# A change to a kernel

A Trainium2 kernel in raw Bass. Each change is traced through the code before it is run; then its result is given, and at the end why.

## The inputs

The reference program's inputs, by name, type and shape:

~~~text
L0_attn_hidden_state: float32 [2, 512, 256]
L0_attn_ln_w: float32 [256]
L0_attn_ln_b: float32 [256]
L0_attn_Wk: float32 [256, 256]
L0_attn_Wv: float32 [256, 256]
L0_attn_Wr: float32 [256, 256]
L0_attn_Wo: float32 [256, 256]
L0_attn_mix_k: float32 [256]
L0_attn_mix_v: float32 [256]
L0_attn_mix_r: float32 [256]
L0_attn_time_decay: float32 [256]
L0_attn_current_token_weight: float32 [256]
L0_ffn_router_w: float32 [256, 16]
L0_ffn_router_b: float32 [16]
L0_ffn_expert_w: float32 [256, 256]
L0_ffn_expert_b: float32 [256]
L1_attn_Wq: float32 [256, 256]
L1_attn_Wk: float32 [256, 256]
L1_attn_Wv: float32 [256, 256]
L1_attn_Wb: float32 [256, 16]
L1_attn_Wo: float32 [256, 256]
L1_attn_conv_q: float32 [4]
L1_attn_conv_k: float32 [4]
L1_attn_conv_v: float32 [4]
L1_attn_onorm_w: float32 [16]
L1_ffn_w12: float32 [8, 256, 256]
L1_ffn_w3: float32 [8, 256, 128]
L1_ffn_router_w: float32 [8, 256]
L1_ffn_expert_bias: float32 [8]
L1_ffn_sw1: float32 [1024, 256]
L1_ffn_sw2: float32 [1024, 256]
L1_ffn_sw3: float32 [256, 1024]
~~~

## The kernel

This version passes the check below. Parts that the changes do not touch are left out, as marked.

~~~python
from contextlib import ExitStack
import concourse.bass as bass
from concourse import mybir
F32 = mybir.dt.float32
F32R = mybir.dt.float32r
U32 = mybir.dt.uint32
ALU = mybir.AluOpType
ACT = mybir.ActivationFunctionType
AX_X = mybir.AxisListType.X
P = 128
B, T, D = 2, 512, 256
N = B * T
NT = N // P
TB = T // P
C = D // P
LN_EPS = 1e-5
class Core:
# ... lines 18 to 21 left out
    def weights(self, ins):
# ... lines 23 to 43 left out
        for n, name in enumerate("qkv"):
# ... lines 45 to 65 left out
    def late_weights(self, ins):
# ... lines 67 to 83 left out
        self.ffn_loads = [
# ... lines 85 to 88 left out
            (self.w3, ins["L1_ffn_w3"].rearrange("e (c p) h -> p e c h", p=P)),
            (self.router[:], ins["L1_ffn_router_w"]),
# ... lines 91 to 97 stand in the diff
        for n in groups:
            if n >= len(banks):
                pe.wait_ge(self.sem("ffn_w_replaced"), n - len(banks) + 1)
            for i, tile in enumerate(self.all_tiles()[n]):
                last = self.nc.tensor.transpose(self.ps[:, banks[n % len(banks)], i * P:(i + 1) * P], tile,
                                                self.ident[:])
            last.then_inc(self.sem("ffn_w_turned"), 1)
    def keep_groups(self, act, groups, banks):
        for n in groups:
            act.wait_ge(self.sem("ffn_w_turned"), n + 1)
            self.nc.scalar.copy(four_tiles(self.all_tiles()[n]), self.ps[:, banks[n % len(banks)], :]
                                .rearrange("p (j i f) -> p j i f", j=2, i=2)).then_inc(self.sem("ffn_w_replaced"), 1)
# ... lines 110 to 118 left out
    def up_tiles(self, k):
        SH, a0, groups = self.SH, 4 * k, []
        for which in range(2):
            for c in range(C):
                cols = slice(c * P, (c + 1) * P)
                if a0 < SH:
                    groups.append([(self.sw1, self.sw2)[which][:, a, cols] for a in range(a0, a0 + 4)])
                else:
                    groups.append([self.w12[:, 2 * (a - SH) + which, cols] for a in range(a0, a0 + 4)])
        return groups
# ... lines 129 to 138 left out
    def masks(self, pool, order):
        g = self.nc.gpsimd
        link = chain(pool, order, self.pool_count)
# ... lines 142 to 172 left out
    def sem(self, name):
        if name not in self.named:
            self.named[name] = self.ctx.enter_context(self.nc.semaphore(name))
        return self.named[name]
    def sem_again(self, name, earlier):
        self.named[name] = self.named[earlier]
        return self.named[name]
# ... lines 180 to 184 left out
    def link(ins):
        count[0] += 1
        ins.then_inc(sem, 1)
        eng.wait_ge(sem, count[0])
# ... lines 189 to 191 left out
class Norm:
    def __init__(self, core, name="ln"):
# ... lines 194 to 200 left out
        self.sem, self.heads = core.sem, 0
# ... lines 202 to 206 left out
    def on_dve(self, dve, link, src, dst, ready=None, order=range(NT), arrived=lambda t: None):
        for t in order:
            arrived(t)
            last = self.tile_stats(src, t)
# ... lines 211 to 214 left out
    def shift_by_mean(self, tiles=slice(0, NT)):
        return self.nc.vector.scalar_tensor_tensor(self.shift[:, tiles], self.mv[:, tiles, 0], -1.0, self.inv[:, tiles],
                                                   ALU.mult, ALU.mult)
    def affine(self, src, dst, t):
        return self.nc.scalar.activation(dst[:, t], src[:, t], ACT.Identity, bias=self.shift[:, t:t + 1],
                                         scale=self.inv[:, t:t + 1])
    def head_on_act(self, act, eps, src, dst, tiles):
# ... lines 222 to 224 left out
        for t in tiles:
            self.affine(src, dst, t).then_inc(self.sem("head_on_act"), 1)
    def head_on_dve(self, dve, link):
        self.inverse_std(dve, link)
        self.shift_by_mean().then_inc(self.sem("head_inverse"), 1)
    def normalize_tile(self, src, dst, t):
        return self.nc.vector.tensor_scalar(dst[:, t, :], src[:, t, :], self.mv[:, t, 0:1], self.inv[:, t:t + 1],
                                            ALU.subtract, ALU.mult)
    def tile_stats(self, src, t):
        return self.nc.vector.bn_stats(self.stats[:, t, :], src[:, t, :])
# ... lines 235 to 238 left out
    def inverse_std(self, dve, link, tiles=slice(0, NT)):
# ... lines 240 to 250 left out
def time_mixing(core, ins):
    nc, sem, norm, x = core.nc, core.sem, core.norm, core.x
    KEY, VALUE, GATE, OUT = range(4)
    with ExitStack() as own:
        def sb(name, shape):
            return own.enter_context(nc.sbuf_tensor(name, shape, F32))
# ... lines 257 to 263 left out
        after_bonus = sb("after_bonus", [P, 2, C])
# ... lines 265 to 269 left out
        xl = sb("xl", [P, NT, D])
# ... lines 271 to 281 left out
        ec = w_nat[:].rearrange("p i c h -> p (i c h)").rearrange("p (c b t) -> p c b t", c=C, b=B)
        ed = xl[:].rearrange("p t d -> p (t d)").rearrange("p (c b t) -> p c b t", c=C, b=B)
# ... lines 284 to 290 stand in the diff
        vec_turned, vec_kept = sem("wkv_vec_turned"), sem("wkv_vec_kept")
        w_turned, w_kept = sem("wkv_w_turned"), sem("wkv_w_kept")
        xl_ready, xl_turned, xs_ready = sem("xl_ready"), sem("xl_turned"), sem("xs_ready")
        mix_ready, proj, k_kept, v_kept, r_kept = (sem("mix_ready"), sem("wkv_proj"), sem("wkv_k_kept"), sem("wkv_v_kept"),
# ... lines 295 to 297 left out
        scan_clipped, scan_exp, after_bonus_ready = sem("scan_clipped"), sem("scan_exp"), sem("after_bonus")
        rest_ready = sem("mix_rest")
        den_ready, den_inverse = sem("den_ready"), sem("den_log_then_inverse")
# ... lines 301 to 311 stand in the diff
                for t in range(0, NT, 2):
                    sp.dma_start(x[:, t:t + 2, :], tiles(hidden)[:, t:t + 2, :]).then_inc(x_in[t // 2], 16)
                for i, name in enumerate(["ln_w", "ln_b", "mix_k", "mix_v", "mix_r", "time_decay",
# ... lines 315 to 317 left out
                for i, name in enumerate(["Wk", "Wv", "Wr", "Wo"]):
# ... lines 319 to 324 left out
            def _(pool):
                made = sem("pool_made")
                nc.gpsimd.memset(core.ident[:], 0.0).then_inc(made, 1)
                pool.wait_ge(made, 1)
                nc.gpsimd.affine_select(out=core.ident[:], in_=core.ident[:], compare_op=ALU.not_equal, fill=1.0,
# ... lines 330 to 335 left out
                nc.gpsimd.memset(num[:, :, :, 0:1], 0.0).then_inc(made, 1)
                nc.gpsimd.memset(den[:, :, :, 0:1], 0.0).then_inc(made, 1)
# ... lines 338 to 345 stand in the diff
                pe.wait_ge(sem("pool_made"), 2)
                pe.wait_ge(vec_in, 7 * 16)
                nc.tensor.transpose(ps[:, 4, 0:7 * C], vec_rows[:], core.ident[0:7 * C, 0:7 * C]).then_inc(vec_turned, 1)
                def turn_weight(i):
                    pe.wait_ge(w_in[i], 16)
                    for h in range(C):
                        for o in range(C):
                            last = nc.tensor.transpose(ps[:, i, h * D + o * P:h * D + (o + 1) * P],
                                                       w_nat[:, i, o, h * P:(h + 1) * P], core.ident[:])
                    last.then_inc(w_turned, 1)
                def turn_rows(b):
                    for c in range(C):
                        for t in range(TB):
                            pe.wait_ge(xl_ready, b * TB + t + 1)
                            last = nc.tensor.transpose(ps[:, 4 + 2 * b + c, t * P:(t + 1) * P],
                                                       xl[:, b * TB + t, c * P:(c + 1) * P], core.ident[:])
# ... lines 362 to 371 left out
                def project(i, b):
                    pe.wait_ge(w_kept, 1 if i == KEY else 4)
                    folded = i == KEY or (i == VALUE and b == 0)
                    if folded:
                        pe.wait_ge(mix_ready, b + 1 if i == KEY else B + 1)
# ... lines 377 to 395 left out
                def add_rows(b):
                    for t in tiles_of[b][::2]:
                        nc.tensor.matmul(ps[:, t // 2, :], core.ident[:], xn[:, t:t + 2, :].rearrange("p t d -> p (t d)"),
                                         start=True, stop=False, skip_group_check=True)
                def project_out(b):
                    pe.wait_ge(rw_ready, b + 1)
                    for t in tiles_of[b]:
# ... lines 403 to 411 left out
                pe.wait_ge(core.f_in, core.f_in_total)
                for b in range(B):
# ... lines 414 to 426 stand in the diff
                def root(n, b):
                    act.wait_ge(var_half, n)
                    a(norm.std[:, half_of[b]], norm.mv[:, half_of[b], 1], ACT.Sqrt, bias=core.ln_eps[:]) \
# ... lines 430 to 474 left out
                def scan_factors(b):
                    act.wait_ge(after_bonus_ready, 1)
                    for c in range(C):
                        act.wait_ge(d_ready, C * b + c + 1)
                        a(ed[:, c, b], diff[:, c, b], ACT.Relu, scale=-1.0, bias=after_bonus[:, 0, c:c + 1]) \
                            .then_inc(scan_clipped, 1)
                        a(ec[:, c, b], diff[:, c, b], ACT.Relu, bias=after_bonus[:, 1, c:c + 1]) \
# ... lines 482 to 509 left out
                    invert(b)
                    gates(b)
                a(warm[:, 5:6], core.ln_eps[:], ACT.Sqrt)
# ... lines 513 to 523 stand in the diff
                V = nc.vector
                link = chain(dve, sem("dve_order"), core.dve_count)
                def stats(src, b):
                    for t in tiles_of[b]:
                        last = norm.tile_stats(src, t)
                    link(last)
                def gather(b):
                    for t in tiles_of[b]:
                        last = V.bn_aggr(norm.mv[:, t, :], norm.stats[:, t, :])
                    last.then_inc(var_half, 1)
                def inverse(dst, n, b):
                    dve.wait_ge(std_half, n)
                    link(V.reciprocal(dst[:, half_of[b]], norm.std[:, half_of[b]]))
                def second_variance(b):
                    own = half_of[b]
# ... lines 539 to 541 left out
                def both_norms(b):
                    own = half_of[b]
                    link(V.tensor_tensor(inv_both[:, own], inv_both[:, own], norm.inv[:, own], ALU.mult))
                    for t in tiles_of[b]:
                        V.tensor_scalar(xl[:, t, :], x[:, t, :], norm.mv[:, t, 0:1], inv_both[:, t:t + 1],
                                        ALU.subtract, ALU.mult).then_inc(xl_ready, 1)
                for t in tiles_of[0]:
# ... lines 549 to 551 left out
                for t in tiles_of[1]:
# ... lines 553 to 565 left out
                def mix_keys(b):
# ... lines 567 to 569 left out
                    last.then_inc(mix_ready, 1)
# ... lines 571 to 577 left out
                last.then_inc(mix_ready, 1)
                dve.wait_ge(decay_exp, 1)
                link(V.tensor_scalar(decay[:], decay[:], -1.0, None, ALU.mult))
                link(V.tensor_tensor(after_bonus[:, 0], vec[:, BONUS, :], decay[:], ALU.add))
                V.tensor_scalar(after_bonus[:, 1], after_bonus[:, 0], -1.0, None, ALU.mult) \
# ... lines 583 to 587 left out
                def weights(b):
# ... lines 589 to 593 left out
                    dve.wait_ge(mix_ready, B)
# ... lines 595 to 621 left out
                def out_stats(tiles_):
                    for t in tiles_:
                        dve.wait_ge(rw_proj, (t // 2 + 1) * 2)
                        last = norm.tile_stats(out_rows, t)
                    link(last)
# ... lines 627 to 634 left out
                gated(0)
                dividend(1)
# ... lines 637 to 658 stand in the diff
        self.outer, self.stage = ExitStack(), ExitStack()
        def place(stack, name, shape, dt=F32):
# ... lines 661 to 669 left out
def expert_choice(core, ins, places):
    nc, sem, norm, x, ps = core.nc, core.sem, core.norm, core.x, core.ps
    after = core.norm_after
    E = 16
    K = N // E
    QUARTERS, HALF, PAD = 4, 2, 32
# ... lines 676 to 682 stand in the diff
        return [(to[:, :, n * D:(n + 1) * D], core.w_qkv[:, n]) for n in range(3)] + [(to[:, :, 3 * D:], core.w_beta)]
    with ExitStack() as own:
        def sb(name, shape):
            return own.enter_context(nc.sbuf_tensor(name, shape, F32))
# ... lines 687 to 723 left out
        exp_in, exp_out, probs_ready = sem("exp_in"), sem("exp_out"), sem("probs_ready")
# ... lines 725 to 727 left out
        bias_made = core.pool_count[0] + 10
        masks_made = bias_made + 1 + QUARTERS
        with nc.Block() as block:
            @block.tensor
            def _(pe):
                def stay_warm(bank, count):
                    for _ in range(count):
                        nc.tensor.transpose(ps[:, bank, 0:P], core.ident[:], core.ident[:])
                stay_warm(LATE_BANKS[1], STAY_WARM[0])
                for b in range(B):
                    pe.wait_ge(xf_ready, (b + 1) * TB // 2)
                    pe.wait_ge(sem("head_on_act"), (b + 1) * TB // 2)
                    for c in range(C):
                        for t in range(TB):
                            last = nc.tensor.transpose(ps[:, 2 * b + c, t * P:(t + 1) * P],
                                                       xf[:, b * TB + t, c * P:(c + 1) * P], core.ident[:])
# ... lines 744 to 751 left out
                def experts(t):
                    for c in range(C):
                        nc.tensor.matmul(z[:, t], xf_t[:, c, t * P:(t + 1) * P], core.w_ec[:, c, 0:D],
                                         start=c == 0, stop=False)
                    nc.tensor.matmul(z[:, t], bias_rows[:], bias_r[:], start=False, stop=True) \
# ... lines 757 to 771 stand in the diff
                pe.wait_ge(ties_counted, 1)
                nc.tensor.matmul(ps[:, PICK_BANK, 0:1], to_quarters[:], wanted[:], start=True, stop=False)
                nc.tensor.matmul(ps[:, PICK_BANK, 0:1], minus_before[:], rank[:, HALF * P - 1:HALF * P],
                                 start=False, stop=True).then_inc(limit_and_g, 1)
                for n, (part, own) in enumerate(((over, core.own_strand), (tied, own_least))):
# ... lines 777 to 783 left out
                core.turn_groups(pe, core.turned_late[BEFORE_PICKS:], LATE_BANKS)
                stay_warm(PROB_BANK, STAY_WARM[1])
            @block.gpsimd
            def _(pool):
                link = chain(pool, sem("masks_order"), core.pool_count)
# ... lines 789 to 802 left out
                link(nc.gpsimd.tensor_copy(to_quarters[:].rearrange("p (q j) -> p q j", q=QUARTERS),
                                           core.ident[0:PAD, 0:PAD].unsqueeze(1).to_broadcast([PAD, QUARTERS, PAD])))
# ... lines 805 to 809 left out
            def _(act):
                after.head_on_act(act, core.ln_eps[:], x, xf, range(1, NT, 2))
# ... lines 812 to 814 left out
                act.wait_ge(core.w_in, core.w_in_total)
                for to, source in projections(0):
# ... lines 817 to 822 stand in the diff
                    for tile in pair:
                        nc.scalar.activation(xf[:, tile], z[:, tile], ACT.Identity, scale=1.0 / D,
# ... lines 825 to 828 left out
                    act.wait_ge(z_moments, done + 3)
                    for tile in pair:
# ... lines 831 to 837 stand in the diff
                    norm.affine(z, xf, t).then_inc(sem("tail_normed"), 1)
                core.keep_groups(act, core.turned_late[BEFORE_PICKS:], LATE_BANKS)
            @block.vector
            def _(dve):
                V = nc.vector
                link = chain(dve, sem("dve_order"), core.dve_count)
                after.head_on_dve(dve, link)
                for t in range(0, NT, 2):
                    after.normalize_tile(x, xf, t).then_inc(xf_ready, 1)
# ... lines 847 to 850 left out
                for n, ((to, source), (high, _)) in enumerate(zip(projections(1), projections(0))):
# ... lines 852 to 860 left out
                V.tensor_tensor(logits[:], logits[:], per_tile(low[:]), ALU.subtract).then_inc(exp_in, 1)
# ... lines 862 to 918 left out
                norm.shift_by_mean().then_inc(sem("tail_inverse"), 1)
                for t in range(NT):
                    dve.wait_ge(sem("tail_normed"), TB + t + 1)
                    link(V.tensor_tensor(x[:, t], x[:, t], xf[:, t], ALU.add))
                    last = after.tile_stats(x, t)
                link(last)
                link(after.gather_stats())
def delta_attention(core, ins, places):
    nc, sem, norm, x, ps, ident = core.nc, core.sem, core.norm, core.x, core.ps, core.ident
# ... lines 928 to 932 left out
    GROUPS = NCH // GROUP
    TAPS = 4
    STAY_WARM = 8
# ... lines 936 to 942 left out
    with outer:
# ... lines 944 to 958 left out
        KEYS, QUERIES = 1, 2
        def of(g, which):
            return 2 * g + which
# ... lines 962 to 976 left out
        with stage:
# ... lines 978 to 988 left out
            ROW_BANKS, QK_BANK, V_BANK, K_BANK, Q_BANK = (0, 1), 2, 3, 4, 5
# ... lines 990 to 1002 left out
            with nc.Block() as block:
# ... lines 1004 to 1010 left out
                def _(pe):
# ... lines 1012 to 1037 left out
                    def convolve(n):
                        j, m = n // GROUP, n % GROUP
                        bank = ROW_BANKS[n % 2]
# ... lines 1041 to 1070 left out
                    def turn(g, part):
                        bank, which = ((K_BANK, 1), (Q_BANK, 0))[part - KEYS]
# ... lines 1073 to 1081 left out
                    def stay_warm(count):
                        for _ in range(count):
                            nc.tensor.transpose(ps[:, V_BANK, 0:P], ident[:], ident[:])
# ... lines 1085 to 1186 left out
                def _(dve):
# ... lines 1188 to 1190 left out
                    def normalize(j):
                        core.norm_after.normalize_tile(x, xa, j).then_inc(xa_ready, 1)
# ... lines 1193 to 1273 left out
        minus_made, MINUS = sem("masks_order"), core.pool_count[0] + 1
# ... lines 1275 to 1278 left out
        ALONE, STAY_WARM = 4, 14
# ... lines 1280 to 1292 left out
        after = core.norm_after
        tiles_of = [[b * TB + g for b in range(B)] for g in range(GROUPS)]
# ... lines 1295 to 1301 left out
        terms_ready, READY_BEFORE = core.sem_again("terms_ready", "xl_ready"), NT + TB
        terms_summed, SUMMED_BEFORE = core.sem_again("terms_summed", "xn_ready"), NT
# ... lines 1304 to 1316 left out
        y_var, y_std, y_inverse, y_normed = sem("y_var"), sem("y_std"), sem("tail_inverse"), sem("tail_normed")
# ... lines 1318 to 1338 left out
        def summed_rows(run, start, stop, width):
            first, _, own, bank, at = run
# ... lines 1341 to 1349 left out
        with nc.Block() as block:
            @block.tensor
            def _(pe):
# ... lines 1353 to 1390 left out
                def stay_warm(count):
                    for _ in range(count):
                        nc.tensor.transpose(ps[:, TURN_BANKS[0], 0:P], ident[:], ident[:])
# ... lines 1394 to 1549 left out
            def _(act):
# ... lines 1551 to 1577 left out
                for which, part in enumerate((K_, V_)):
                    nc.scalar.copy(key_value[:, :, :, which], qkv[:, :, part - 1]).then_inc(pairs_ready, 1)
# ... lines 1580 to 1666 left out
            def _(pool):
# ... lines 1668 to 1676 left out
                g_.tensor_scalar(minus_ident, ident[:], -1.0, 0.0, ALU.mult, ALU.add).then_inc(minus_made, 1)
# ... lines 1678 to 1693 left out
            def _(dve):
# ... lines 1695 to 1794 left out
                def stats_y(g):
                    dve.wait_ge(wo_done, g + 1)
                    for b, t in enumerate(tiles_of[g]):
                        last = V.bn_stats(norm.stats[:, t, :], ps[:, OUT_BANKS[g], b * D:(b + 1) * D])
                    link(last)
                    for t in tiles_of[g]:
# ... lines 1801 to 1807 left out
                def add_y(g):
                    for b, t in enumerate(tiles_of[g]):
# ... lines 1810 to 1812 left out
                def stats_x(g):
                    if g < GROUPS - 1:
                        dve.wait_ge(zeroed, 2 + B * (g + 1))
                    for t in tiles_of[g]:
                        last = after.tile_stats(x, t)
                    link(last)
                    for t in tiles_of[g]:
                        last = V.bn_aggr(after.mv[:, t, :], after.stats[:, t, :])
# ... lines 1821 to 1849 left out
def expert_mixture(core, ins, out):
    nc, sem, norm, x, ps, ident = core.nc, core.sem, core.norm, core.x, core.ps, core.ident
    E = 8
    SH = core.SH
    HI, LO = 0, 1
    PRODUCTS = ((HI, HI), (HI, LO), (LO, HI))
    SLOTS = 2 * NT + E - 1
    STEPS, EARLY, LAG = B * SH, 9, 3
    ROW_PARTS = (0, 2, NT)
    RESULT_PARTS = ((0, 8), (8, 16), (16, 20), (20, SLOTS))
    with ExitStack() as own:
        def sb(name, shape, dt=F32):
            return own.enter_context(nc.sbuf_tensor(name, shape, dt))
# ... lines 1863 to 1882 left out
        tiles_of = sb("tiles_of_expert", [P, E])
# ... lines 1884 to 1895 left out
        both, upto_tile = (spare[:, P + k * NT * E:P + (k + 1) * NT * E].rearrange("p (e t) -> p e t", e=E)
                           for k in (2, 3))
# ... lines 1898 to 1904 left out
        after = core.norm_after
# ... lines 1906 to 1911 left out
        xm_hi_kept, xm_lo_kept, hidden_hi, hidden_lo = (sem("xm_hi_kept"), sem("xm_lo_kept"), sem("hidden_hi"),
                                                        sem("hidden_lo"))
        rows_kept = sem("routed_rows_kept")
# ... lines 1915 to 1922 left out
        def quad(k):
            tiles_, a0 = core.up_tiles(k), 4 * k
            groups_ = []
            for which in range(2):
                for c in range(C):
                    if a0 < SH:
                        places = [(gate_r, up_r)[which][:, part, c, a0:a0 + 4, :] for part in (HI, LO)]
                    else:
                        places = [routed_up[:, part, c, a0 - SH:a0 - SH + 4, which * P:(which + 1) * P]
                                  for part in (HI, LO)]
                    groups_.append((tiles_[C * which + c], [four(ap) for ap in places]))
# ... lines 1934 to 1940 left out
        groups = list(quads[0])
        for k in range(1, 4):
            groups += pairs[2 * k - 2] + quads[k] + pairs[2 * k - 1]
        groups += pairs[6] + pairs[7]
# ... lines 1945 to 1951 stand in the diff
        def shared(n):
            return n + 1 if n < EARLY else n + 1 + SLOTS
# ... lines 1954 to 1959 stand in the diff
        def turned_rows(j):
            return ps[:, j % 2, 0:D]
        def ups(n):
            return 2 * (n + 1) if n < EARLY else 2 * (n + 1) + SLOTS
        def up_tile(j):
            return 2 * EARLY + j + 1
        COMBINED = {STEPS - 4: (0, 1), STEPS - 3: (2, 3)}
        shares = core.stored[:, 0:2 * TB * P].rearrange("p (k t f) -> p k t f", k=2, t=TB)
        SHARES_STEP, SHARES_MADE = STEPS - 4, len(groups) + 2 * TB
        ROUTER, TURNED, KEPT_LO = 1, B * C, B * C + C
        Y_READY, HIDDEN_TURNED, X_SHIFTED = NT // 2, 2, 1
        with nc.Block() as block:
            @block.tensor
            def _(pe):
                for c in range(C):
                    last = nc.tensor.transpose(ps[:, 3, c * E:(c + 1) * E], core.router[:, c * P:(c + 1) * P],
                                               ident[0:E, 0:E])
                last.then_inc(xm_turned, 1)
                for b in range(B):
                    pe.wait_ge(xm_ready, (b + 1) * TB // 2)
                    pe.wait_ge(sem("head_on_act"), NT + (b + 1) * TB // 2)
                    for c in range(C):
                        if b and c:
                            pe.wait_ge(xm_kept, ROUTER)
                        for t in range(TB):
                            last = nc.tensor.transpose(ps[:, 2 * b + c, t * P:(t + 1) * P],
                                                       xm[:, b * TB + t, c * P:(c + 1) * P], ident[:])
                        last.then_inc(xm_turned, 1)
                def score():
                    for t in range(NT):
                        if t == 0:
                            pe.wait_ge(xm_kept, ROUTER + C)
                        if t == TB:
                            pe.wait_ge(xm_lo_kept, KEPT_LO)
# ... lines 1994 to 1997 left out
                def count():
                    pe.wait_ge(routed, CHOSEN)
                    for k, weights in enumerate((core.ones[:], upto_own)):
# ... lines 2001 to 2004 left out
                def up(n):
                    b, a = n // SH, n % SH
                    bank = up_bank(n)
# ... lines 2008 to 2017 stand in the diff
                            last = nc.tensor.matmul(ps[:, bank + which, :], w[:, wp, c, a, :],
# ... lines 2019 to 2024 stand in the diff
                    pe.wait_ge(*kept(pairs[a // 2][0]))
                    if n == 0:
                        pe.wait_ge(scores_kept, 1)
                    for t in range(TB):
                        for i, (wp, hp) in enumerate(PRODUCTS):
# ... lines 2030 to 2045 left out
                def own_experts(start, stop):
                    pe.wait_ge(routed, OWNED)
                    _, loaded = nc.values_load_multi_w_load_instructions(
                        owner[0:1, start:stop], engines=[mybir.EngineType.PE], min_val=0, max_val=E - 1,
                        skip_runtime_bounds_check_because="a count of comparisons, clamped to the last expert")
                    expert.update(zip(range(start, stop), loaded))
                def turn_rows(j):
                    if j in ROW_PARTS:
                        pe.wait_ge(rows_in[ROW_PARTS.index(j)], 16)
                    if j >= 2:
                        pe.wait_ge(xm_lo_kept, KEPT_LO + j - 1)
                    else:
                        pe.wait_ge(xm_ready, Y_READY + 2 * (j + 1))
                    for c in range(C):
                        last = nc.tensor.transpose(turned_rows(j)[:, c * P:(c + 1) * P], rows[:, j, c * P:(c + 1) * P],
                                                   ident[:])
                    last.then_inc(xm_turned, 1)
                def up_routed(j):
                    pe.wait_ge(xm_lo_kept, KEPT_LO + j + 1)
                    pe.wait_ge(prod_ready, tile(j - 2) if j >= 2 else shared(EARLY - 2 + j))
                    if j == 0:
                        pe.wait_ge(*kept(groups[-1]))
                    for i, (c, wp, xp) in enumerate((c, *parts) for c in range(C) for parts in PRODUCTS):
# ... lines 2069 to 2072 left out
                def turn_hidden(j):
                    pe.wait_ge(prod_ready, tile(j))
                    if j:
                        pe.wait_ge(hidden_lo, tile(j - 1))
                    nc.tensor.transpose(ps[:, 6, 0:P], routed_hidden[:, j % 3], ident[:]).then_inc(scores_done, 1)
                def down_routed(j):
                    pe.wait_ge(hidden_lo, tile(j))
                    if j:
                        pe.wait_ge(rows_kept, j)
                    for i, (wp, hp) in enumerate(PRODUCTS):
                        last = nc.tensor.matmul(ps[:, 7, 0:D], routed_t[j % 2][:, hp],
                                                routed_down[:, wp, bass.DynSlice(expert[j], 1), :], start=i == 0,
                                                stop=i == len(PRODUCTS) - 1)
                    last.then_inc(down_done, 1)
                for n in range(EARLY):
                    up(n)
                    if n == 0:
                        score()
                    if n == COUNT_STEP:
# ... lines 2092 to 2101 stand in the diff
                        turn_rows(j)
                    if 1 <= j <= SLOTS:
                        up_routed(j - 1)
                    if j >= 3:
                        turn_hidden(j - 3)
                    if j >= 4:
# ... lines 2108 to 2115 stand in the diff
                    if n - LAG == STEPS - 1:
                        combine(TB)
                        combine(TB + 1)
                    if n - LAG >= EARLY:
# ... lines 2120 to 2123 left out
            def _(act):
                a = nc.scalar.activation
                def high_weights(n):
                    nc.scalar.copy(groups[n][1][HI], four_tiles(groups[n][0])).then_inc(kept_act, 1)
                after.head_on_act(act, core.ln_eps[:], x, xm, range(1, NT, 2))
# ... lines 2129 to 2136 left out
                for c in range(C):
                    act.wait_ge(xm_lo_kept, c + 1)
# ... lines 2139 to 2161 left out
                def keep_rows(j):
                    act.wait_ge(down_done, tile(j))
                    nc.scalar.copy(rows[:, j], ps[:, 7, 0:D]).then_inc(rows_kept, 1)
                for n in range(EARLY):
# ... lines 2166 to 2176 left out
                high(EARLY - 1)
                for j in range(SLOTS + 4):
# ... lines 2179 to 2182 left out
                    if j == SLOTS + 2:
                        silu(EARLY)
# ... lines 2185 to 2188 left out
                for n in range(EARLY + 1, STEPS):
                    silu(n)
                    high(n - 1)
                    if n == SHARES_STEP:
                        act.wait_ge(results_out, 16 * (1 + len(RESULT_PARTS)))
                        for k in range(2):
                            for t in range(TB):
                                a(shares[:, k, t], ident[:], ACT.Copy, scale=share[:, k, TB + t:TB + t + 1]) \
# ... lines 2197 to 2205 left out
            def _(sp):
                sp.wait_ge(rows_out, 16 * 2 * NT)
                for part, start in enumerate(ROW_PARTS):
                    stop = (ROW_PARTS + (SLOTS,))[part + 1]
                    sp.wait_ge(*kept(quads[1][-1] if part < 2 else groups[-1]))
                    sp.dma_start(rows[:, start:stop], tiles(core.rows_dram)[:, start:stop, :]) \
                        .then_inc(rows_in[part], 16)
                for start, stop in RESULT_PARTS:
                    sp.wait_ge(rows_kept, stop)
# ... lines 2215 to 2222 left out
            def _(pool):
                link = chain(pool, sem("masks_order"), core.pool_count)
# ... lines 2225 to 2240 left out
            def _(dve):
                V = nc.vector
                link = chain(dve, sem("dve_order"), core.dve_count)
                after.head_on_dve(dve, link)
                for t in range(0, NT, 2):
                    after.normalize_tile(x, xm, t).then_inc(xm_ready, 1)
                def low_weights(n):
                    dve.wait_ge(kept_act, n + 1)
                    V.tensor_tensor(groups[n][1][LO], four_tiles(groups[n][0]), groups[n][1][HI], ALU.subtract) \
                        .then_inc(kept_dve, 1)
                for b in range(B):
                    for n in range(2 * b, 2 * b + 2):
                        low_weights(n)
                    for c in range(C):
                        dve.wait_ge(xm_hi_kept, C * b + c + 1)
                        V.tensor_tensor(xm_r[:, LO, c, b * T:(b + 1) * T], ps[:, C * b + c, :],
                                        xm_r[:, HI, c, b * T:(b + 1) * T], ALU.subtract).then_inc(xm_lo_kept, 1)
                for c in range(C):
                    V.tensor_copy(xm_t[:, c, T:], ps[:, C + c, :]).then_inc(xm_lo_kept, 1)
# ... lines 2260 to 2262 left out
                def choose():
# ... lines 2264 to 2276 left out
                    dve.wait_ge(sem("masks_order"), masks_made)
                    V.tensor_tensor(both.rearrange("p e t -> p t e"), first[:], second[:], ALU.add).then_inc(routed, 1)
                def place_tokens():
# ... lines 2280 to 2286 left out
                    link(V.tensor_reduce(tiles_of[:], weighed, AX_X, ALU.add))
                    link(V.tensor_tensor_scan(end[:], core.ones[:, 0:E], tiles_of[:], 0.0, ALU.mult, ALU.add))
                    link(V.tensor_tensor(tiles_of[:], end[:], tiles_of[:], ALU.subtract))
# ... lines 2290 to 2307 left out
                def product(n):
                    dve.wait_ge(silu_ready, shared(n))
                    dve.wait_ge(up_done, ups(n))
                    if n >= 4:
                        dve.wait_ge(hidden_lo, shared(n - 4))
                    V.tensor_tensor(hidden[:, n % 4, :], gated[:, n % 2, :], ps[:, up_bank(n) + 1, :], ALU.mult) \
                        .then_inc(prod_ready, 1)
                def low(n):
                    dve.wait_ge(hidden_hi, shared(n))
                    V.tensor_tensor(hidden_r[:, n % 2, LO, :], hidden[:, n % 4, :], hidden_r[:, n % 2, HI, :],
                                    ALU.subtract).then_inc(hidden_lo, 1)
                def low_rows(j):
                    dve.wait_ge(xm_hi_kept, TURNED + j + 1)
                    V.tensor_tensor(rows_t[j % 2][:, LO], turned_rows(j).rearrange("p (c f) -> p c f", c=C),
                                    rows_t[j % 2][:, HI], ALU.subtract).then_inc(xm_lo_kept, 1)
# ... lines 2323 to 2328 left out
                def low_routed(j):
                    dve.wait_ge(hidden_hi, tile(j))
                    V.tensor_tensor(routed_t[j % 2][:, LO], ps[:, 6, 0:P], routed_t[j % 2][:, HI], ALU.subtract) \
                        .then_inc(hidden_lo, 1)
# ... lines 2333 to 2345 left out
                def roots(b):
                    norm.inverse_std(dve, link, of_batch[b])
                    norm.shift_by_mean(of_batch[b]).then_inc(norm.var_ready, 1)
# ... lines 2349 to 2414 left out
        core = Core(nc, ctx)
        core.x = core.sb("x", [P, NT, D])
        core.ident = core.sb("ident", [P, P])
        core.ones = core.sb("ones", [P, P])
        core.ln_eps = core.sb("ln_eps", [P, 1])
        core.l2_eps = core.sb("l2_eps", [P, 1])
        core.ps = ctx.enter_context(nc.psum_tensor("ps", [P, 8, 512], F32))
        core.norm = Norm(core)
        core.norm_after = Norm(core, "ln_after")
        core.dve_count, core.pool_count = [0], [0]
# ... lines 2425 to 2453 left out
~~~

## The check

Each version is built for the chip and then run in the instruction-level simulator with its race detector on. The run must end, and the outputs must be finite and agree with the reference within bounds. A version can fail by a data race, a semaphore race, a deadlock, NaN or inf, wrong values, a read of memory that it has not written, or a refusal by the build. The simulator fills memory that was never written with NaN and refuses most reads of bytes that still belong to an earlier tile.

## Change 1, to the kernel above

~~~diff
--- before.py
+++ after.py
@@ -91,7 +91,7 @@
             (self.expert_bias[:], ins["L1_ffn_expert_bias"].partition_broadcast(P)),
         ]
         self.f_in_total = 16 * len(self.ffn_loads)
-        self.turned_early = (range(0, 2), range(2, 4), range(4, 6), range(6, 12))
+        self.turned_early = (range(0, 2), range(2, 4), range(4, 7), range(7, 12))
         self.turned_late = range(12, len(self.all_tiles()))
         self.turn_banks = range(4, 8)
     def turn_groups(self, pe, groups, banks):
@@ -284,7 +284,7 @@
         LN_W, LN_B, MIX_K, MIX_V, MIX_R, DECAY, BONUS = range(7)
         out_rows = core.ps[:, 0:4, :].rearrange("p a (s d) -> p (a s) d", s=2)
         BEFORE = -3.0e38
-        STAY_WARM = 18
+        WARM_PER_TILE = 5
         CAP = 40.0
         w_in, vec_in = [sem(f"wkv_w_in_{n}") for n in range(4)], sem("wkv_vec_in")
         x_in = [sem(f"x_in_{n}") for n in range(NT // 2)]
@@ -301,11 +301,14 @@
         rw_ready, rw_proj, xn_ready = sem("rw_ready"), sem("rw_proj"), sem("xn_ready")
         var_half, std_half = sem("ln_var_half"), sem("ln_std_half")
         tail_inverse, tail_normed = sem("tail_inverse"), sem("tail_normed")
+        tail_rows, ROWS_BEFORE = core.sem_again("tail_rows_done", "after_bonus"), 1
+        first_inverse, INVERSE_BEFORE = core.sem_again("first_tail_inverse", "mix_ready"), B + 1
         after = core.norm_after
         ps = core.ps
         hidden = ins["L0_attn_hidden_state"].rearrange("b t d -> (b t) d")
         tiles_of = [range(b * TB, (b + 1) * TB) for b in range(B)]
         half_of = [slice(b * TB, (b + 1) * TB) for b in range(B)]
+        added_by_pool = *tiles_of[0], TB + 1, TB + 3
         with nc.Block() as block:
             @block.sync
             def _(sp):
@@ -338,8 +341,11 @@
                 nc.gpsimd.memset(cap[:], CAP).then_inc(made, 1)
                 core.masks(pool, sem("masks_order"))
                 link = chain(pool, sem("masks_order"), core.pool_count)
-                for t in tiles_of[0]:
-                    pool.wait_ge(xl_ready, NT + t + 1)
+                for t in added_by_pool:
+                    if t < TB:
+                        pool.wait_ge(xl_ready, NT + t + 1)
+                    else:
+                        pool.wait_ge(tail_normed, t - TB + 1)
                     link(nc.gpsimd.tensor_tensor(x[:, t], x[:, t], xl[:, t], ALU.add))
             @block.tensor
             def _(pe):
@@ -414,13 +420,24 @@
                     pe.wait_ge(r_kept, C * (b + 1))
                     core.turn_groups(pe, core.turned_early[b], core.turn_banks)
                     project_out(b)
-                for groups in core.turned_early[B:]:
-                    core.turn_groups(pe, groups, core.turn_banks)
-                idle = core.turned_early[-1][-1]
+                def stay_warm(bank):
+                    for n in range(WARM_PER_TILE):
+                        nc.tensor.transpose(ps[:, bank, 0:P], core.ident[:], core.ident[:])
+                core.turn_groups(pe, core.turned_early[2], core.turn_banks)
+                idle = core.turned_early[3][0]
+                pe.wait_ge(sem("ffn_w_replaced"), idle - len(core.turn_banks) + 1)
+                for n in range(TB):
+                    pe.wait_ge(xl_ready, NT + n + 1)
+                    stay_warm(core.turn_banks[idle % len(core.turn_banks)])
+                for n in range(TB):
+                    pe.wait_ge(tail_normed, n + 1)
+                    stay_warm(core.turn_banks[idle % len(core.turn_banks)])
+                core.turn_groups(pe, core.turned_early[3], core.turn_banks)
+                idle = core.turned_early[3][-1] - len(core.turn_banks) + 1
                 pe.wait_ge(sem("ffn_w_replaced"), idle + 1)
-                for n in range(STAY_WARM):
-                    nc.tensor.transpose(ps[:, core.turn_banks[idle % len(core.turn_banks)], 0:P], core.ident[:],
-                                        core.ident[:])
+                for n in range(2):
+                    pe.wait_ge(tail_rows, ROWS_BEFORE + NT - 2 + n)
+                    stay_warm(core.turn_banks[idle % len(core.turn_banks)])
             @block.scalar
             def _(act):
                 a = nc.scalar.activation
@@ -513,11 +530,15 @@
                 for groups in core.turned_early[:B]:
                     core.keep_groups(act, groups, core.turn_banks)
                 root(5, 0)
-                core.keep_groups(act, core.turned_early[2], core.turn_banks)
+                act.wait_ge(first_inverse, INVERSE_BEFORE + 1)
+                for t in tiles_of[0]:
+                    norm.affine(out_rows, xl, t).then_inc(xl_ready, 1)
+                core.keep_groups(act, core.turned_early[2][:1], core.turn_banks)
                 root(6, 1)
                 act.wait_ge(tail_inverse, 1)
                 for t in tiles_of[1]:
                     norm.affine(out_rows, xl, t).then_inc(tail_normed, 1)
+                core.keep_groups(act, core.turned_early[2][1:], core.turn_banks)
                 core.keep_groups(act, core.turned_early[3], core.turn_banks)
             @block.vector
             def _(dve):
@@ -637,22 +658,26 @@
                 gated(1)
                 out_stats(tiles_of[0])
                 gather(0)
-                out_stats(tiles_of[1][:2])
+                out_stats(tiles_of[1][:1])
                 inverse(norm.inv, 5, 0)
-                for t in tiles_of[0]:
-                    norm.normalize_tile(out_rows, xl, t).then_inc(xl_ready, 1)
-                out_stats(tiles_of[1][2:])
+                norm.shift_by_mean(half_of[0]).then_inc(first_inverse, 1)
+                out_stats(tiles_of[1][1:])
                 gather(1)
                 inverse(norm.inv, 6, 1)
                 norm.shift_by_mean(half_of[1]).then_inc(tail_inverse, 1)
-                for n, t in enumerate(tiles_of[0]):
-                    dve.wait_ge(sem("masks_order"), core.pool_count[0] - TB + n + 1)
-                    after.tile_stats(x, t)
+                def tail_stats(t):
+                    if t in added_by_pool:
+                        before = core.pool_count[0] - len(added_by_pool)
+                        dve.wait_ge(sem("masks_order"), before + added_by_pool.index(t) + 1)
+                    after.tile_stats(x, t).then_inc(tail_rows, 1)
+                for t in tiles_of[0]:
+                    tail_stats(t)
                 for t in tiles_of[1]:
-                    dve.wait_ge(tail_normed, t - TB + 1)
-                    link(V.tensor_tensor(x[:, t], x[:, t], xl[:, t], ALU.add))
-                    last = after.tile_stats(x, t)
-                link(last)
+                    if t not in added_by_pool:
+                        dve.wait_ge(tail_normed, t - TB + 1)
+                        link(V.tensor_tensor(x[:, t], x[:, t], xl[:, t], ALU.add))
+                    tail_stats(t)
+                dve.wait_ge(tail_rows, ROWS_BEFORE + NT)
                 link(after.gather_stats())
 class AttentionPlaces:
     def __init__(self, nc):
@@ -676,7 +701,7 @@
     LOGIT_BANK, PROB_BANK, PICK_BANK = 4, 5, 6
     LATE_BANKS = (4, 7)
     STAY_WARM = 21, 64
-    BEFORE_PICKS = 7
+    AT_LOGITS, BEFORE_PICKS = 2, 9
     w_hi_kept = core.sem("proj_w_high")
     def projections(part):
         to = places.w_r[:, part]
@@ -757,15 +782,16 @@
                         .then_inc(z_done, 1)
                 pe.wait_ge(sem("masks_order"), bias_made)
                 experts(0)
-                experts(1)
+                pe.wait_ge(exp_in, 1)
+                core.turn_groups(pe, core.turned_late[:AT_LOGITS], LATE_BANKS)
                 pe.wait_ge(probs_ready, 1)
                 for half in range(HALF):
                     last = nc.tensor.transpose(probs_t[:, half * P:(half + 1) * P],
                                                probs[:, half].rearrange("p q e -> p (q e)"), core.ident[:])
                 last.then_inc(probs_turned, 1)
-                for t in range(2, NT):
+                for t in range(1, NT):
                     experts(t)
-                for n in range(BEFORE_PICKS):
+                for n in range(AT_LOGITS, BEFORE_PICKS):
                     core.turn_groups(pe, core.turned_late[n:n + 1], LATE_BANKS)
                     stay_warm(PICK_BANK, 2)
                 pe.wait_ge(sem("masks_order"), masks_made)
@@ -817,6 +843,7 @@
                     nc.scalar.copy(to, source).then_inc(w_hi_kept, 1)
                 act.wait_ge(exp_in, 1)
                 nc.scalar.activation(raised[:], logits[:], ACT.Exp).then_inc(exp_out, 1)
+                core.keep_groups(act, core.turned_late[:AT_LOGITS], LATE_BANKS)
                 for t in range(0, NT, 2):
                     pair, done = (t, t + 1), 5 * t // 2
                     act.wait_ge(z_done, t + 2)
@@ -831,7 +858,7 @@
                         nc.scalar.activation(xf[:, tile], z[:, tile], ACT.Square, scale=1.0 / D ** 0.5,
                                              bias=centre[:, tile:tile + 1], accum_out=norm.mv[:, tile, 1:2]) \
                             .then_inc(z_moments, 1)
-                core.keep_groups(act, core.turned_late[0:BEFORE_PICKS], LATE_BANKS)
+                core.keep_groups(act, core.turned_late[AT_LOGITS:BEFORE_PICKS], LATE_BANKS)
                 norm.on_act(act, core.ln_eps[:])
                 act.wait_ge(sem("tail_inverse"), 2)
                 for t in range(NT):
@@ -1945,7 +1972,7 @@
         masks_made = core.pool_count[0] + 2
         def kept(group):
             return kept_dve, [g is group for g in groups].index(True) + 1
-        COUNT_STEP, PLACE_STEP, WEIGH_STEP = 1, 1, 5
+        COUNT_STEP, PLACE_STEP, WEIGH_STEP, LOAD_STEPS = 1, 1, 5, (5, 6, 7)
         def groups_of(step):
             start = AHEAD + sum(PER_STEP[:step])
             return range(start, start + PER_STEP[step]) if step < len(PER_STEP) else ()
@@ -1954,6 +1981,8 @@
         def tile(j):
             return EARLY + j + 1
         def up_bank(n):
+            if n > EARLY and (n - EARLY) % 2:
+                return 0
             return 4 + 2 * ((n - EARLY) % 2)
         def summed(t):
             return ps[:, t // 2, t % 2 * D:(t % 2 + 1) * D]
@@ -2008,10 +2037,10 @@
                     pe.wait_ge(xm_lo_kept, C * (b + 1))
                     if n >= 2:
                         pe.wait_ge(prod_ready, shared(n - 2))
-                    if n in (EARLY, EARLY + 1):
+                    if n == EARLY:
                         pe.wait_ge(prod_ready, tile(SLOTS - 1))
-                        pe.wait_ge(hidden_lo, tile(SLOTS - 1) if n > EARLY else 1)
-                        pe.wait_ge(rows_kept, SLOTS if n > EARLY else 1)
+                    if n == EARLY + 1:
+                        pe.wait_ge(xm_lo_kept, KEPT_LO + SLOTS)
                     for which, w in enumerate((gate_r, up_r)):
                         pe.wait_ge(*kept(quads[a // 4][C * which + C - 1]))
                         for i, (c, wp, xp) in enumerate((c, *parts) for c in range(C) for parts in PRODUCTS):
@@ -2019,6 +2048,8 @@
                                                     xm_r[:, xp, c, b * T:(b + 1) * T], start=i == 0,
                                                     stop=i == C * len(PRODUCTS) - 1)
                         last.then_inc(up_done, 1)
+                        if n == EARLY + 1:
+                            down_routed(SLOTS - 2 + which)
                 def down(n):
                     b, a = n // SH, n % SH
                     pe.wait_ge(hidden_lo, shared(n))
@@ -2092,10 +2123,10 @@
                         count()
                     if n >= LAG:
                         down(n - LAG)
+                    if n in LOAD_STEPS:
+                        own_experts(8 * LOAD_STEPS.index(n), min(8 * LOAD_STEPS.index(n) + 8, SLOTS))
                 for n in range(EARLY - LAG, EARLY - 1):
                     down(n)
-                for start in range(0, SLOTS, 8):
-                    own_experts(start, min(start + 8, SLOTS))
                 down(EARLY - 1)
                 for j in range(SLOTS + 2):
                     if j < SLOTS:
@@ -2108,8 +2139,6 @@
                         down_routed(j - 4)
                 up(EARLY)
                 turn_hidden(SLOTS - 1)
-                down_routed(SLOTS - 2)
-                down_routed(SLOTS - 1)
                 for n in range(EARLY + 1, STEPS + LAG):
                     if n < STEPS:
                         up(n)
~~~

### Trace

1. Hunks in order.
 - `turned_early`: the third range becomes 4..6 and the fourth 7..11.
 - Time mixing names: `STAY_WARM` gives way to `WARM_PER_TILE`. `tail_rows` reuses `after_bonus` (base 1), `first_inverse` reuses `mix_ready` (base 3), and `added_by_pool` = (0,1,2,3,5,7).
 - Pool: six adds into `x` instead of four.
 - PE tail: warm transposes into banks 7 and 4, paced by `xl_ready`, `tail_normed` and `tail_rows`.
 - ACT: affines for tiles 0..3 from PSUM banks 0 and 1 into `xl`; keeping of groups 4..6 is split.
 - DVE: `normalize_tile` is removed, `shift_by_mean(half_of[0])` and `tail_stats` are added.
 - Expert choice: groups 12 and 13 turn after `exp_in`, `experts(1)` moves later, `BEFORE_PICKS` is 9.
 - Mixture: `own_experts` moves to steps 5, 6, 7. `up_bank` gives banks 0/1 for n = 10, 12, 14 and so on. The entry waits change, and `down_routed(21)` and `(22)` move inside `up(10)`.

2. Reused semaphore `after_bonus`. The printed increment is one, on the DVE instruction writing `after_bonus[:, 1]`, and ACT waits for 1. `tail_stats` adds 8, also from DVE, reaching 9. PE waits for 1+8-2+n, that is 7 and 8; DVE waits for 9. All increments come from one in-order engine, so no wait can be met by a foreign increment. `mix_ready` gets 1 per `mix_keys(b)` plus one more, total 3, agreeing with PE's `B + 1`. `first_inverse` makes it 4 and ACT waits for 4.

3. `xl_ready` now has two incrementing engines. DVE gives 8 in `both_norms`, then ACT gives 9..12. Could an ACT increment stand in for a DVE one? ACT increments only after `first_inverse`, which follows rows projected by PE, and PE had already waited for 8. The total stays 12, and the later `READY_BEFORE` of `NT + TB` = 12 agrees.

4. New ACT affine on tiles 0..3. It reads `out_rows`, `shift` and `inv`, and writes `xl`. `inverse(norm.inv, 5, 0)` is linked, then `shift_by_mean(half_of[0])` increments `first_inverse`, and ACT waits for it. DVE had waited for `rw_proj` before its statistics, so PE's writes to banks 0 and 1 are ordered before the read. Meanwhile DVE runs `out_stats(tiles_of[1][1:])` on tiles 5..7, banks 2 and 3, and PE writes banks 4..7. No bank × quadrant is shared; the Trainium skill's PSUM page makes even two reads of one a collision. `xl` is also `ed`, and DVE's uses precede `first_inverse`.

5. Is there a cycle at the tail? PE turns groups 4, 5, 6 with waits for `ffn_w_replaced` 1, 2, 3; ACT has kept groups 0..3, giving 4. Then `idle` = 7 and the wait is 4, so bank 7 is free. PE waits for `xl_ready` 9..12 from ACT. ACT needs `first_inverse`, for which DVE needs `root(5, 0)` and tile 4's projection, both issued earlier. Next PE waits for `tail_normed` 1..4. Before that ACT keeps group 4, needing `ffn_w_turned` 5, already given. Groups 7..11 wait for 4..8: ACT keeps 5 and 6 after the affines, then 7, which needs only PE's turn of 7. The last `idle` is 11-4+1 = 8, wait 9, bank 4; groups 9..11 lie in banks 5..7. This closes without a cycle.

6. Pool adds. For t=5 it waits for `tail_normed` 2, for t=7 it waits for 4, each matching ACT's order over tiles 4..7. The pool body is traced before the vector body, so `core.pool_count[0] - 6` is the base. Tile 5 has index 4, so DVE waits for base+5; tile 7 waits for base+6. DVE adds tiles 4 and 6 itself behind `link`. Each tile has one adder, and its statistics follow that adder. `gather_stats` follows the wait for 9. Pool's operands are SBUF only, as its lack of PSUM access demands.

7. Expert choice, PE. `experts(0)`, wait `exp_in` 1, then groups 12 and 13. 12%2=0 gives bank 4, the logits' bank; 13 gives bank 7. Could bank 4 still be read? DVE's last printed step before the turn is `V.tensor_tensor(logits[:], logits[:], ...)` with `exp_in`, and ACT then reads `logits[:]`. If `logits` lay in bank 4 this would collide with `Exp`. Its allocation is left out; the printed lines do not show it in PSUM. The replaced waits are 11 and 12, met by groups 0..11.

8. ACT runs `Exp`, keeps 12 and 13 (turned 13, 14), then waits for `z_done` 2. PE gives that after `probs_ready`, which hangs on `exp_out`, issued earlier on ACT. DVE's lines between are left out, so a DVE wait for a moment of tile 0 or 1 before `probs_ready` cannot be excluded. Nothing printed shows one. Groups 14..20 wait for 13..19. ACT keeps them after the z pairs, and PE's `experts(1..7)` come before the turns. The remainder from index 9 begins at 21 on both engines. Coverage is complete.

9. `own_experts`: `SLOTS` = 23, so calls are (0,8), (8,16), (16,23), every slot once. The wait `routed, OWNED` now falls at n=5 after `up(5)`, which had needed product 3. `PLACE_STEP` is 1 and PE's `count()` is at step 1, so DVE should have passed placing; the exact call lines are left out. Even if the increment came at step 5 on DVE, `up(5)` and `down(2)` precede the wait. The same 23 values were live together before, so that peak does not rise in the printed code.

10. Banks 0 and 1 for `up(10)`. Earlier users are `turned_rows(j)` in banks j%2. The new wait is `KEPT_LO + SLOTS` = 6+23 = 29. `xm_lo_kept` receives 4 lows, 2 copies and 23 `low_rows`, and each `low_rows` waits for ACT's high copy. So both readers are done. Batch 0's sums in `summed(0..3)` share these banks; `turn_rows(0)` and `(1)` had waited for `xm_ready` 6 and 8, two tiles per bank, so they were drained first.

11. Later bank users. `up(11)` uses banks 4/5 and waits for product 9, in the same banks. `up(12)` uses 0/1 and waits for product 10. `combine(TB)` concerns tiles from 4, whose `summed` is banks 2 and 3. `COMBINED` names tiles 0..3, but `shares` is filled only from `share[:, k, TB + t]`, so PE has no printed weights for batch 0. That points to a combine outside PSUM for batch 0. `product` reads `up_bank(n) + 1`; the body of `silu` is left out.

12. `up(9)` in banks 4/5 waits for `prod_ready, tile(22)`, the last reader of the routed up results; the dropped waits for 1 were vacuous. Banks 6/7 are no longer written by `up(10)`, so dropping `hidden_lo, tile(22)` and `rows_kept, 23` exposes nothing there. `down_routed(21)` follows the first half, `(22)` the second, into bank 7, each waiting for `rows_kept` 21 and 22. `turn_hidden(22)` stays before both. ACT's `silu(9)` needs only `up(9)`, so `keep_rows(21)` is reachable. `down_done` order remains 21, 22, then `down(9)` at n=12. Each accumulation group inside `up(10)` closes before the next there starts, in another bank.

13. Nothing found fails. The riskiest access is `up(10)` into banks 0/1, closed by `pe.wait_ge(xm_lo_kept, KEPT_LO + SLOTS)`. Next are bank 4 behind `exp_in` and the left-out DVE order before `probs_ready`. The forecast is a pass, with doubt resting on those unseen lines.

Verdict before the run: it passes the check (chance of passing: 80 in 100).

### Result

The version passed the check. It also gave the right result on a Trainium2 chip.

## Why change 1 passed

A near version failed with a data race:

~~~text
PsumBankConflict: PSUM bank conflict (core 0): Activation READ(ps) and the earlier PE WRITE(ps) both use PSUM bank 7, partitions 0-31, and nothing orders them: the earlier instruction is PE instruction #187 and engine Activation is only synchronized with PE instructions through #177.
Prior Instruction I-522 :  PE Matmult out=[dt.float32@ps_set+3584:[[4096, 128], [1, 128]]] in=[dt.float32@ident_set:[[128, 128], [1, 128]], dt.float32@ident_set:[[128, 128], [1, 128]]] start_tensor_calc=True stop_tensor_calc=True is_transpose=True tile_size=(128, 128) tile_position=(0, 0) 
[cut]
~~~

From that version to this one:

~~~diff
--- before.py
+++ after.py
@@ -434,5 +434,5 @@
                     stay_warm(core.turn_banks[idle % len(core.turn_banks)])
                 core.turn_groups(pe, core.turned_early[3], core.turn_banks)
-                idle = core.turned_early[3][0]
+                idle = core.turned_early[3][-1] - len(core.turn_banks) + 1
                 pe.wait_ge(sem("ffn_w_replaced"), idle + 1)
                 for n in range(2):
~~~

The easiest place to break was the last warm-up on PE. Its transposes write a turn bank while ACT may still be keeping groups 7..11. `turn_banks` is `range(4, 8)`, so group n uses bank 4 + n % 4. Groups 8, 9, 10 and 11 therefore end in banks 4, 5, 6 and 7.

The passing line sets `idle` to `core.turned_early[3][-1] - len(core.turn_banks) + 1`, which is 11 - 4 + 1 = 8. PE waits for `ffn_w_replaced` 9, so group 8 has been kept. `stay_warm` then writes bank 4, which no later early group uses.

The near version used `core.turned_early[3][0]`, which is 7. It waited for 8, so group 7 had been kept, but bank 7 by then also held group 11. ACT's copy of group 11 waits for `ffn_w_turned` 12, which covers PE's turns and not the transposes after them. The message names this pairing: an Activation read and an earlier PE transpose of `ident`, both in bank 7, with ACT synchronized only through PE #177 while the write is #187. That the read is the copy of group 11 is likely, since the message cuts it off.

The deciding rule is the skill's PSUM page: two engines on one bank × quadrant must be ordered. The race detector enforces it, as the message shows.

The trace in hindsight. The forecast was right. Step 5 decided it: idle 8, wait 9, bank 4, with groups 9..11 in banks 5..7.

Step 4 is false in "PE writes banks 4..7". `first_inverse` follows only the wait `rw_proj` 6, for tile 4, so PE may still be projecting tiles 6 and 7 into bank 3. ACT's reads of banks 0 and 1 stay clear of that. Step 2 calls the first increment of `after_bonus` printed, but the line that would carry it is left out; only ACT's wait for 1 is printed.

Steps 7, 8, 9 and 11 rested partly on left-out lines: where `logits` lies, the DVE order before `probs_ready`, the calls that place tokens, and the combine for batch 0, which was a guess. The pass settles that none of these failed in the simulator, and the chip gave the right result.

To carry over. When idle PE transposes reuse a rotating PSUM bank, find the last group turned into that bank before them, not the first, and check that the wait covers the keeping of that last group.
